# A change to a kernel

A Trainium2 kernel in raw Bass. Each change is traced through the code before it is run; then its result is given, and at the end why.

## The inputs

The reference program's inputs, by name, type and shape:

~~~text
x: float32 [8, 56, 128]
ctx_1024: float32 [8, 1500, 128]
L0_xattn_sa_ln_g: float32 [128]
L0_xattn_sa_ln_b: float32 [128]
L0_xattn_sa_in_w: float32 [384, 128]
L0_xattn_sa_in_b: float32 [384]
L0_xattn_sa_out_w: float32 [128, 128]
L0_xattn_sa_out_b: float32 [128]
L0_xattn_ca_q_ln_g: float32 [128]
L0_xattn_ca_q_ln_b: float32 [128]
L0_xattn_ca_kv_ln_g: float32 [128]
L0_xattn_ca_kv_ln_b: float32 [128]
L0_xattn_ca_in_w: float32 [384, 128]
L0_xattn_ca_in_b: float32 [384]
L0_xattn_ca_out_w: float32 [128, 128]
L0_xattn_ca_out_b: float32 [128]
L0_xattn_moe_ln_g: float32 [128]
L0_xattn_moe_ln_b: float32 [128]
L0_xattn_router_w: float32 [8, 128]
L0_xattn_router_b: float32 [8]
L0_xattn_e_fc1_w: float32 [8, 512, 128]
L0_xattn_e_fc1_b: float32 [8, 512]
L0_xattn_e_fc2_w: float32 [8, 128, 512]
L0_xattn_e_fc2_b: float32 [8, 128]
L1_xattn_Wq: float32 [128, 128]
L1_xattn_bq: float32 [128]
L1_xattn_Wk: float32 [128, 128]
L1_xattn_bk: float32 [128]
L1_xattn_Wv: float32 [128, 128]
L1_xattn_bv: float32 [128]
L1_xattn_Wo: float32 [128, 128]
L1_xattn_bo: float32 [128]
L1_xattn_ln_gamma: float32 [128]
L1_xattn_ln_beta: float32 [128]
~~~

## The kernel

This version passes the check below. Parts that the changes do not touch are left out, as marked.

~~~python
from contextlib import ExitStack
import numpy as np
import concourse.bass as bass
from concourse import mybir
ALU = mybir.AluOpType
ACT = mybir.ActivationFunctionType
AX = mybir.AxisListType
F32 = mybir.dt.float32
BF16 = mybir.dt.bfloat16
B, L, D, T = 8, 56, 128, 1500
H, DH = 16, 8
E, DFF = 8, 512
EPS = 1e-5
N = B * L
TT, TP = 4, 112
PAIRS = H // 2
PR = 2 * DH
K_PART = (0, 0, 0, 1, 1, 2)
Q_PART = (0, 1, 2, 0, 1, 0)
TERMS = len(K_PART)
SROWS = TERMS * PR
MROWS = 2
KROWS = SROWS + MROWS
PC = 2 * L
KC = 125
NCH = T // KC
STEPS = NCH
HSTEP = STEPS // 2
TPAD = KC * (NCH - 1) + 128
THIRD = T // 3
CPT = NCH // 3
VW = 9
VCOLS = 160
SCALE = float(DH) ** -0.5
TILES = PAIRS * 3
CPE = DFF // D
FC1_AHEAD = 2
PTB = 4
WB = 3
N_LN = 5
RB0, TRI0 = 3 * D, 3 * D + E
K_STEP, BACK_STEP, V_STEP, FORTH_STEP, CTX_STEP = 0, 3, 4, 7, STEPS - 3
Q2_STEP, Q1_STEP = 1, 10
START_TILES = 18
def spread_tiles(own, per):
    tiles = [(0, j) for j in range(TILES - own, TILES)] + [(1, j) for j in range(TILES)]
    assert sum(per) == len(tiles)
    return [tiles[sum(per[:k]):sum(per[:k + 1])] for k in range(STEPS)]
STEP_TILES = spread_tiles(0, (3, 3, 3, 2, 2, 2, 2, 2, 1, 1, 2, 1))
OWN_MX_STEP, NEXT_MX_STEP = 1, 6
FIRST_TILES = spread_tiles(TILES - START_TILES, (3, 3, 3, 3, 2, 2, 3, 3, 2, 2, 2, 2))
FIRST_OWN_MX_STEP, FIRST_NEXT_MX_STEP = 3, 8
SA_STEPS = B + 4
SA_PIECES = {1: (("t", 0, 0), ("t", 0, 1)), 2: (("t", 0, 2),), 3: (("k", 0, 0),), 4: (("k", 0, 1),),
             5: (("k", 0, 2),), 7: (("t", 1, 0),), 8: (("t", 1, 1),), 9: (("t", 1, 2),)}
class Unit:
    def __init__(self, s, it, c):
        self.s, self.it, self.c = s, it, c
        self.par = c % 2
        self.u = c if it is None else it * 2 + c
    def __add__(self, d):
        return Unit(self.s, self.it, self.c + d)
    def exists(self):
        return self.it is not None or 0 <= self.c < B
    def first(self):
        return self.it is None and self.c == 0
    def tiles(self, k):
        if not (self + 1).exists():
            return []
        return FIRST_TILES[k] if self.first() else STEP_TILES[k]
    def mx_steps(self):
        return (FIRST_OWN_MX_STEP, FIRST_NEXT_MX_STEP) if self.first() else (OWN_MX_STEP, NEXT_MX_STEP)
    def count(self, per, off):
        base = (B * self.s + self.c) * per + off
        return base if self.it is None else self.it * (2 * per) + base
    def pass_par_count(self, per, off):
        base = self.c // 2 * per + off
        return base if self.it is None else self.it * per + base
    def par_count(self, per, off):
        base = (B // 2 * self.s + self.c // 2) * per + off
        return base if self.it is None else self.it * per + base
def wait(eng, sem, value):
    if not isinstance(value, int) or value > 0:
        eng.wait_ge(sem, value)
def run_windows(s, window):
    for u in range(B):
        window(Unit(s, None, u))
def build_kernel(nc, x_in, ctx_in, ctxT_in, watt_in, vec_in, rows_in, rwT_in, w1T_in, w2T_in, b2_in,
                 ident_in, mask_in, out):
    with ExitStack() as ctx:
        def sb(name, shape, dt=F32):
            return ctx.enter_context(nc.sbuf_tensor(name, shape, dt))
        def sem(name):
            return ctx.enter_context(nc.semaphore(name))
        ST = ctx.enter_context(nc.psum_tensor("ST", [128, 2, 2, 512], F32))
        SM = ctx.enter_context(nc.psum_tensor("SM", [128, 2, 512], F32))
        PO = ctx.enter_context(nc.psum_tensor("PO", [128, 512], F32))
        MI = ctx.enter_context(nc.psum_tensor("MI", [128, 512], F32))
        MX = [ST[0:MROWS * 4, k % 2, 0, 4 * PC:4 * PC + L].bitcast(BF16) for k in (NEXT_MX_STEP, OWN_MX_STEP)]
        OT = ST[:, FORTH_STEP % 2, 1, 4 * PC:4 * PC + L]
# ... lines 101 to 122 left out
        qst = [sb(f"qst{i}", [KROWS, PAIRS, PC], BF16) for i in range(2)]
# ... lines 124 to 126 left out
        kst = [sb(f"kst{i}", [KROWS, PAIRS, TPAD], BF16) for i in range(2)]
# ... lines 128 to 134 left out
        PT = sb("PT", [128, PTB, 2, 4 * PC])
# ... lines 136 to 139 left out
        mxp = sb("mxp", [PC, PAIRS, 3])
# ... lines 141 to 157 left out
        rank = sb("rank", [TP, TT, E])
        top = sb("top", [TP, 3, TT])
        gates = sb("gates", [TP, TT, E])
        gT = sb("gT", [E, N])
        moe = sb("moe", [128, 4 * DFF + CPE * N])
        w1s = [moe[:, DFF * i:DFF * (i + 1)] for i in range(2)]
        w2s = [moe[:, DFF * (2 + i):DFF * (3 + i)].rearrange("f (c d) -> f c d", d=D) for i in range(2)]
        h1 = moe[:, 4 * DFF:].rearrange("f (c n) -> f c n", c=CPE)
        K_BANKS = (ST[:, 0, 0], ST[:, 0, 1], MI)
        def tile_bank(j, banks):
            if j % banks < banks - 2:
                return ST[0:PC, 1, j % banks, 0:THIRD]
            return SM[0:PC, j % 2, 0:THIRD]
        def bias_q(layer):
            return vec[:, WB * layer:WB * layer + 1]
        def bias_k(layer):
            return vec[:, WB * layer + 1:WB * layer + 2]
        def bias_v(layer):
            return vec[:, WB * layer + 2:WB * layer + 3]
        def ln_vec(n, which):
            at = 3 * WB + 2 * n + which
            return vec[:, at:at + 1]
        LN_SA, LN_CAQ, LN_CAKV, LN_MOE, LN_L1 = range(N_LN)
        X_LN = (LN_SA, LN_CAQ, LN_MOE, LN_L1)
# ... lines 182 to 211 left out
        qst_ready, sm_full, sm_red, nmx_ready, m1_ready, mparts_ready, mx_full, mx_evac = (
            sem("qst_ready"), sem("sm_full"), sem("sm_red"), sem("nmx_ready"), sem("m1_ready"),
            sem("mparts_ready"), sem("mx_full"), sem("mx_evac"))
# ... lines 215 to 227 left out
        def _(sp):
# ... lines 229 to 232 left out
            def load_ctx(n):
                if n.it is not None or n.c >= 2:
                    sp.wait_ge(xt_full, (n + -2).count(3, 3))
                src = ctx_in[bass.ds(n.u, 1)].rearrange("a (p c) d -> (a p) c d", c=NCH)
                sp.dma_start(cx[n.par][:], src).then_inc(ld_ctx[n.par], 16)
            def load_xT(n):
                sp.wait_ge(vp_full, (n + -2).count(3, 3))
                src = ctxT_in[bass.ds(n.u, 1)].rearrange("a d t -> (a d) t")
                sp.dma_start(xT[n.par][:], src).then_inc(ld_xT[n.par], 16)
# ... lines 242 to 247 left out
            def load_expert(e, j):
                sp.dma_start(w1s[j], w1T_in[bass.ds(e, 1)].rearrange("a i f -> (a i) f")).then_inc(ld_exp[j], 16)
                sp.dma_start(w2s[j], w2T_in[bass.ds(e, 1)].rearrange("a f c d -> (a f) c d")).then_inc(ld_exp[j], 16)
            def load_qall(n):
                for part, ready in enumerate((q1_ready, q2_ready, q3_ready)):
                    sp.wait_ge(ready, n + 1)
                    for t in range(TERMS):
                        if Q_PART[t] == part:
                            sp.dma_start(qall[t * PR:(t + 1) * PR], qsplit[:, part, :]).then_inc(qall_loaded, 16)
# ... lines 257 to 261 left out
            def restack(n, half):
                split = n.count(3, 3) if n.it is None else sp.to_reg(n.count(3, 3))
                if n.s or n.it is not None or n.c >= 2:
                    sp.wait_ge(st_full, (n + -2).count(STEPS, HSTEP * (half + 1)))
                sp.wait_ge(k3_done, split)
                for t in range(TERMS):
                    sp.dma_start(kst[n.par][t * PR:(t + 1) * PR, 4 * half:4 * half + 4, 0:T],
                                 ksplit[n.par][64 * half:64 * half + 64, K_PART[t], :]
                                 ).then_inc(kst_loaded[half][n.par], 16)
            def shift(n, half):
                sp.wait_ge(mx_evac, n.count(2, half + 1))
                sp.dma_start(qst[n.par][SROWS:KROWS, 4 * half:4 * half + 4, :], mrow[:, half, :]
                             ).then_inc(shift_loaded[half][n.par], 16)
            def window(n):
                if n.s == 0 and (n + 3).exists():
                    load_ctx(n + 3)
                if (n + 1).exists():
                    restack(n + 1, 1)
                shift(n, 1)
                if (n + 2).exists():
                    restack(n + 2, 0)
                if (n + 1).exists():
                    shift(n + 1, 0)
                if n.s == 1 and (n + 3).exists():
                    load_xT(n + 3)
# ... lines 287 to 318 left out
        def _(pool):
# ... lines 320 to 327 left out
            def spread_q(b):
                pool.wait_ge(sa_q, 1)
                wait(pool, sa_sm_full, b - 1)
                nc.gpsimd.tensor_tensor(
                    qbd[:, b % 2], q_sa[:, L * b:L * (b + 1)].unsqueeze(1).broadcast_to([128, H, L]),
                    mask[:, 0:H].unsqueeze(2).broadcast_to([128, H, L]), ALU.mult).then_inc(sa_qbd, 1)
            def token_rstd(n):
                pool.wait_ge(xvar_ready, n + 1)
                nc.gpsimd.tensor_tensor(xrstd[:], xvar[:], half_neg[0:TP, 0:TT], ALU.pow).then_inc(xrstd_ready, 1)
            def ctx_rstd(n):
                pool.wait_ge(cvar_ready, n.count(1, 1))
                nc.gpsimd.tensor_tensor(crstd[:], cvar[:], half_neg[0:KC, 0:NCH], ALU.pow).then_inc(crstd_ready, 1)
            def k_rest(n, i):
                wait(pool, k3_done, n.count(3, i - 2))
                pool.wait_ge(k_evac, n.count(6, 2 * i + 2))
                c = slice(THIRD * i, THIRD * (i + 1))
                nc.gpsimd.tensor_tensor(kr[:, c], kf[:, c], ksplit[n.par][:, 0, c], ALU.subtract).then_inc(kr_done, 1)
            def k_third_part(n, i):
                pool.wait_ge(k2_done, n.count(3, i + 1))
                c = slice(THIRD * i, THIRD * (i + 1))
                nc.gpsimd.tensor_tensor(ksplit[n.par][:, 2, c], kr[:, c], ksplit[n.par][:, 1, c],
                                        ALU.subtract).then_inc(k3_done, 1)
            def gates_exp():
                pool.wait_ge(gexp_in, 1)
                nc.gpsimd.tensor_tensor(gates[:], euler[:], lg[:], ALU.pow).then_inc(gexp_done, 1)
            def k_parts(n, ln_unit, between=None):
                k_rest(n, 0)
                k_rest(n, 1)
                if between is not None:
                    between()
                k_third_part(n, 0)
                k_rest(n, 2)
                k_third_part(n, 1)
                k_third_part(n, 2)
                if ln_unit is not None:
                    ctx_rstd(ln_unit)
            def ctx_normalise(n):
                pool.wait_ge(crstd_ready, n.count(1, 1))
                for i in range(3):
                    for c in range(CPT * i, CPT * (i + 1)):
                        last = nc.gpsimd.tensor_scalar(cx[n.par][:, c], cx[n.par][:, c], cmv[:, c, 0:1],
                                                       crstd[:, c:c + 1], ALU.subtract, ALU.mult)
                    last.then_inc(cn_ready, 1)
            def window(n):
                ln_unit = n + 3 if n.s == 0 and (n + 3).exists() else None
                if (n + 2).exists():
                    k_parts(n + 2, ln_unit)
                if ln_unit is not None:
                    ctx_normalise(ln_unit)
# ... lines 377 to 407 left out
        def _(act):
            def evac_sa_v():
                for i in range(2):
                    act.wait_ge(sa_vp_full, i + 1)
                    if i == 0:
                        act.wait_ge(v_ones, 1)
                    dst = vaug_sa[:, 4 * i:4 * i + 4, 0:H * VW].rearrange("k b (h c) -> k b h c", c=VW)[:, :, :, 0:DH]
                    nc.scalar.activation(dst, ST[0:L, 0, i].rearrange("k (b h c) -> k b h c", b=4, c=DH),
                                         ACT.Copy).then_inc(sa_v_evac, 1)
            def evac_xT(n, thirds=range(3)):
                for i in thirds:
                    act.wait_ge(xt_full, n.count(3, i + 1))
                    if i == 0 and (n.it is not None or n.c >= 2):
                        act.wait_ge(vp_full, (n + -2).count(3, 3))
                    nc.scalar.activation(xT[n.par][:, THIRD * i:THIRD * (i + 1)], MI[:, 0:THIRD], ACT.Identity,
                                         bias=ln_vec(LN_CAKV, 1), scale=ln_vec(LN_CAKV, 0)).then_inc(xt_evac, 1)
            def evac_k(n, i, bank=MI):
                act.wait_ge(kp_full, n.count(3, i + 1))
                if i == 0:
                    for half in range(2):
                        wait(act, kst_loaded[half][n.par], n.par_count(16 * TERMS, 0))
                wait(act, kr_done, n.count(3, i - 2))
                c = slice(THIRD * i, THIRD * (i + 1))
                nc.scalar.activation(kf[:, c], bank[:, 0:THIRD], ACT.Identity, bias=bias_k(n.s + 1)).then_inc(k_evac, 1)
                nc.scalar.activation(ksplit[n.par][:, 0, c], bank[:, 0:THIRD], ACT.Identity,
                                     bias=bias_k(n.s + 1)).then_inc(k_evac, 1)
            def evac_v(n, i):
                act.wait_ge(vp_full, n.count(3, i + 1))
                if i == 0:
                    if n.s == 0 and n.it is None and n.c < 2:
                        act.wait_ge(v_ones, 1)
                    else:
                        act.wait_ge(pv_done, (n + -2).count(STEPS, STEPS))
                dst = vaug[n.par][:, CPT * i:CPT * (i + 1), 0:H * VW].rearrange(
                    "k b (h c) -> k b h c", c=VW)[:, :, :, 0:DH]
                nc.scalar.activation(dst, MI[0:KC, :].rearrange("k (b h c) -> k b h c", b=CPT, c=DH),
                                     ACT.Copy).then_inc(v_evac, 1)
            def evac_mx(n, half):
                act.wait_ge(mx_full, n.count(2, half + 1))
                prev = n + -1
                if n.s or n.it is not None or n.c >= 1:
                    act.wait_ge(shift_loaded[half][prev.par], prev.par_count(16, 16))
                nc.scalar.activation(mrow[:, half, :], MX[half], ACT.Copy
                                     ).then_inc(mx_evac, 1)
            def exp_step(n, k):
                act.wait_ge(st_full, n.count(STEPS, k + 1))
                wait(act, pv_done, n.count(STEPS, k + 1 - PTB))
                nc.scalar.activation(PT[:, k % PTB], ST[:, k % 2, :, 0:4 * PC], ACT.Exp, scale=SCALE
                                     ).then_inc(exp_done, 1)
            def evac_po(n):
                act.wait_ge(pv_done, n.count(STEPS, STEPS))
                nc.scalar.activation(po[:], PO[:, 0:2 * PC], ACT.Copy).then_inc(po_evac, 1)
            def evac_on(n):
                act.wait_ge(ld_vec, 16)
                act.wait_ge(ont_full, n.count(1, 1))
                nc.scalar.activation(attnT[:, bass.ds(n.u * L, L)], OT, ACT.Identity,
                                     bias=bias_v(n.s + 1)).then_inc(ont_evac, 1)
# ... lines 465 to 482 left out
            def start_pass(s):
                first = Unit(s, None, 0)
                for i in range(3):
                    evac_v(first, i)
                if s == 0:
                    evac_xT(first + 2, (0, 1))
                evac_mx(first, 0)
                if s == 0:
                    evac_xT(first + 2, (2,))
            def finish_pass(s):
                last = Unit(s, None, B - 1)
                evac_po(last)
                evac_on(last)
# ... lines 496 to 502 left out
            def evac_piece(kind, unit, third):
                n = Unit(0, None, unit)
                if kind == "t":
                    evac_xT(n, (third,))
                else:
                    evac_k(n, third)
            for i in range(SA_STEPS):
# ... lines 510 to 517 left out
                if 0 <= i - 1 < B:
                    b = i - 1
                    act.wait_ge(sa_tp_full, b + 1)
                    wait(act, sa_pv, b - 1)
                    nc.scalar.activation(PT[0:L, b % 2], ST[0:L, b % 2, :, 0:4 * PC], ACT.Copy).then_inc(sa_pt, 1)
                if i < B:
                    act.wait_ge(sa_sub, i + 1)
                    nc.scalar.activation(p_sa[:, i % 2], p_sa[:, i % 2], ACT.Exp, scale=SCALE).then_inc(sa_exp, 1)
                if 0 <= i - 2 < B:
                    b = i - 2
                    act.wait_ge(sa_pv, b + 1)
                    wait(act, sa_pot, b)
                    nc.scalar.activation(po[:], PO[:, 0:2 * PC], ACT.Copy).then_inc(sa_po, 1)
                if len(pieces) > 1:
# ... lines 532 to 540 left out
            def gelus(it):
                for i in range(2 * CPE):
                    act.wait_ge(ld_vec, 16)
                    act.wait_ge(fc1_full, it * (2 * CPE) + (i + 1))
                    if not isinstance(it, int) or i >= CPE:
                        act.wait_ge(fc2_step, it * (2 * CPE) + (i + 1 - CPE))
                    c = i % CPE
                    nc.scalar.activation(h1[:, c], ST[:, c // 2, c % 2, 0:N], ACT.Gelu,
                                         bias=vec[:, bass.ds(it * (2 * CPE) + (B1_AT + i), 1)]).then_inc(gelu_done, 1)
# ... lines 550 to 558 left out
        def _(dve):
# ... lines 560 to 580 left out
            def token_gain(n):
                dve.wait_ge(lnt_full, n + 1)
                if n == 0:
                    dve.wait_ge(ld_vec, 16)
                nc.vector.tensor_scalar(hT[:], SM[:, 0, 0:N], ln_vec(X_LN[n], 0), ln_vec(X_LN[n], 1),
                                        ALU.mult, ALU.add).then_inc(hT_ready, 1)
            def split_q(n):
                dve.wait_ge(qp_full, n + 1)
                if n:
                    dve.wait_ge(qall_loaded, 16 * TERMS * n)
                nc.vector.tensor_scalar(qf[:], SM[:, 0, 0:N], bias_q(n + 1), None, ALU.add).then_inc(qf_ready, 1)
                dve.wait_ge(qf_ready, n + 1)
                nc.vector.tensor_copy(qsplit[:, 0], qf[:]).then_inc(q1_ready, 1)
# ... lines 594 to 599 left out
            def ctx_stats(n, chunks):
                if chunks[0] == 0:
                    dve.wait_ge(ld_ctx[n.par], n.par_count(16, 16))
                for c in chunks:
                    last = nc.vector.bn_stats(cstat[:, c], cx[n.par][:, c])
                if chunks[-1] == NCH - 1:
                    last.then_inc(cstat_ready, 1)
            def ctx_aggregate(n):
                for c in range(NCH):
                    last = nc.vector.bn_aggr(cmv[:, c], cstat[:, c])
                last.then_inc(cmv_ready, 1)
                dve.wait_ge(cmv_ready, n.count(1, 1))
                nc.vector.tensor_scalar(cvar[:], cmv[:, :, 1], EPS, None, ALU.add).then_inc(cvar_ready, 1)
            def ctx_normalise(n, thirds=range(3)):
                dve.wait_ge(crstd_ready, n.count(1, 1))
                for i in thirds:
                    for c in range(CPT * i, CPT * (i + 1)):
                        last = nc.vector.tensor_scalar(cx[n.par][:, c], cx[n.par][:, c], cmv[:, c, 0:1],
                                                       crstd[:, c:c + 1], ALU.subtract, ALU.mult)
                    last.then_inc(cn_ready, 1)
            def k_second_part(n, i):
                dve.wait_ge(kr_done, n.count(3, i + 1))
                c = slice(THIRD * i, THIRD * (i + 1))
                nc.vector.tensor_copy(ksplit[n.par][:, 1, c], kr[:, c]).then_inc(k2_done, 1)
            def reduce_tile(n, j, banks=2):
                dve.wait_ge(sm_full, n.count(TILES, j + 1))
                nc.vector.tensor_reduce(mxp[:, j // 3, j % 3:j % 3 + 1], tile_bank(j, banks), AX.X,
                                        ALU.max).then_inc(sm_red, 1)
            def max_parts(n, half):
                dve.wait_ge(sm_red, n.count(TILES, TILES // 2 * (half + 1)))
                nc.vector.tensor_reduce(nmx[:], mxp[:, 4 * half:4 * half + 4], AX.X, ALU.max, negate=True
                                        ).then_inc(nmx_ready, 1)
                wait(dve, mx_full, n.count(2, half))
                dve.wait_ge(nmx_ready, n.count(2, half + 1))
                nc.vector.tensor_copy(mparts[:, 0], nmx[:]).then_inc(m1_ready, 1)
                dve.wait_ge(m1_ready, n.count(2, half + 1))
                nc.vector.tensor_tensor(mparts[:, 1], nmx[:], mparts[:, 0], ALU.subtract).then_inc(mparts_ready, 1)
            def place_q(n, half):
                if n.it is None and n.c == 0 and half == 0:
                    dve.wait_ge(qall_loaded, 16 * TERMS * (n.s + 1))
                if n.s or n.it is not None or n.c >= 2:
                    dve.wait_ge(st_full, (n + -2).count(STEPS, HSTEP * (half + 1)))
                pairs = slice(4 * half, 4 * half + 4)
                for hh in range(2):
                    last = nc.vector.tensor_scalar(
                        qst[n.par][0:SROWS, pairs, L * hh:L * (hh + 1)], qall[:, pairs, bass.ds(n.u * L, L)],
                        mask[0:SROWS, H + hh:H + hh + 1], None, ALU.mult)
                last.then_inc(qst_ready, 1)
            def normalise(bank, full, rden_sem, done, full_at, rden_at, par):
                dve.wait_ge(full, full_at)
                heads = bank[0:L].rearrange("q (h x) -> q h x", x=32)
                nc.vector.reciprocal(rden[:], heads[:, :, DH]).then_inc(rden_sem, 1)
                dve.wait_ge(rden_sem, rden_at)
                nc.vector.tensor_tensor(on[:, par], heads[:, :, 0:DH],
                                        rden[:].unsqueeze(2).broadcast_to([L, H, DH]), ALU.mult).then_inc(done, 1)
            def normalise_unit(n):
                normalise(MI, pot_full, rden_ready, norm_done, n.count(1, 1), n.count(1, 1), n.par)
            def add_projection(n):
                dve.wait_ge(op_full, n + 1)
                nc.vector.tensor_tensor(xt[:], xt[:], PO[0:TP, :].rearrange("p (t d) -> p t d", t=TT), ALU.add
                                        ).then_inc(x_added, 1)
            def window(n):
                nxt, k_unit = n + 1, n + 2
                ln_unit = n + 3 if n.s == 0 and (n + 3).exists() else None
                if not nxt.exists():
                    max_parts(n, 1)
                for k in range(STEPS):
                    tiles = n.tiles(k)
                    if tiles:
                        if k == 5 and ln_unit is not None:
                            dve.wait_ge(cstat_ready, ln_unit.count(1, 1))
                        reduce_tile(n + tiles[0][0], tiles[0][1])
                        if k == 0 and not n.first():
                            max_parts(n, 1)
                    if k == BACK_STEP and (n + -1).exists():
                        normalise_unit(n + -1)
                    if nxt.exists():
                        if k == Q2_STEP:
                            place_q(nxt, 1)
                        if k == Q1_STEP and k_unit.exists():
                            place_q(k_unit, 0)
                        for ahead, j in tiles[1:]:
                            reduce_tile(n + ahead, j)
                            if not ahead and j == TILES - 1:
                                max_parts(n, 1)
                        if (1, TILES // 2 - 1) in tiles:
                            max_parts(nxt, 0)
                    if 0 <= k - K_STEP - 1 < 3 and k_unit.exists():
                        k_second_part(k_unit, k - K_STEP - 1)
                    if ln_unit is not None:
                        if k in (1, 2, 3, 4):
                            ctx_stats(ln_unit, range(3 * (k - 1), 3 * k))
                        if k == 5:
                            if ln_unit.it is not None or ln_unit.c > 3:
                                dve.wait_ge(cn_ready, (ln_unit + -1).count(3, 3))
                            ctx_aggregate(ln_unit)
# ... lines 696 to 711 left out
            for i in range(SA_STEPS):
                if i < B:
                    dve.wait_ge(sa_sm_full, i + 1)
                    wait(dve, sa_sub, i)
                    scores = SM[0:PC, 0, 0:N].rearrange("q (p k) -> q p k", p=PAIRS)
                    nc.vector.tensor_reduce(nmx_sa[:], scores, AX.X, ALU.max, negate=True).then_inc(sa_max, 1)
                    dve.wait_ge(sa_max, i + 1)
                    wait(dve, sa_tp_full, i - 1)
                    nc.vector.tensor_tensor(p_sa[:, i % 2], scores,
                                            nmx_sa[:].unsqueeze(2).broadcast_to([PC, PAIRS, L]), ALU.add
# ... lines 722 to 763 left out
            for w in range(4):
                last = nc.vector.scalar_tensor_tensor(out=wt[:, 1, w], in0=wt[:, 0, w], scalar=gam[:, w:w + 1],
                                                      in1=watt[:, 2, w], op0=ALU.mult, op1=ALU.subtract)
            last.then_inc(tern3, 1)
            dve.wait_ge(tern3, 1)
            nc.vector.tensor_tensor(watt[:, 2], watt[:, 2], wt[:, 1], ALU.add).then_inc(wq_ready, 1)
            def start_pass(s):
                first = Unit(s, None, 0)
                place_q(first, 0)
                for j in range(START_TILES):
                    reduce_tile(first, j, banks=4)
                    if j == 3:
                        place_q(first, 1)
                    if j == START_TILES - 2:
                        place_q(first + 1, 0)
                    if j in (1, 4, 7):
                        k_second_part(first + 1, j // 3)
                    if j == TILES // 2 - 1:
                        max_parts(first, 0)
            def finish_pass(s):
                normalise_unit(Unit(s, None, B - 1))
                add_projection(s + 1)
            start_pass(0)
            run_windows(0, window)
            finish_pass(0)
            v0 = Unit(1, None, 0)
            token_ln(2)
            token_gain(2)
            k_second_part(v0, 0)
            dve.wait_ge(ld_rows, 48)
            dve.wait_ge(rt_full, 1)
# ... lines 795 to 802 left out
            nc.vector.tensor_tensor(cmp[:, 1], other, mine, ALU.is_equal)
            nc.vector.tensor_reduce(top[:, 0], lg[:], AX.X, ALU.max).then_inc(cmp_ready, 1)
            dve.wait_ge(cmp_ready, 1)
            eq = cmp[:, 1].rearrange("p t e f -> p t (e f)")
# ... lines 807 to 819 left out
            dve.wait_ge(gate_step, 1)
            nc.vector.tensor_reduce(top[:, 1], gates[:], AX.X, ALU.add).then_inc(gate_step, 1)
            dve.wait_ge(gate_step, 2)
            nc.vector.reciprocal(top[:, 2], top[:, 1]).then_inc(gate_step, 1)
# ... lines 824 to 828 left out
            def add_experts(it):
                for j in range(2):
                    dve.wait_ge(fc2_step, it * (2 * CPE) + (j + 1) * CPE)
                    wait(dve, expert_added, it * 2 + j)
                    for t in range(TT):
                        last = nc.vector.scalar_tensor_tensor(
                            out=xt[:, t], in0=SM[0:TP, j, D * t:D * (t + 1)], scalar=gates[:, t, bass.ds(it * 2 + j, 1)],
                            in1=xt[:, t], op0=ALU.mult, op1=ALU.add)
                    last.then_inc(expert_added, 1)
# ... lines 838 to 855 left out
        def _(pe):
            mm = nc.tensor.matmul
            def misc_free(prev):
                if prev is not None:
                    pe.wait_ge(*prev)
            def transpose_tokens(n):
                pe.wait_ge(xn_ready, n + 1)
                for t in range(TT):
                    last = nc.tensor.transpose(SM[:, 0, TP * t:TP * (t + 1)], xn[:, t], ident[0:TP, 0:TP])
                last.then_inc(lnt_full, 1)
            def project_q(n, ln):
                pe.wait_ge(hT_ready, ln + 1)
                mm(SM[:, 0, 0:N], watt[:, n + 1, 0], hT[:], start=True, stop=True).then_inc(qp_full, 1)
            def project_out(n, done):
                pe.wait_ge(*done)
                for t in range(TT):
                    tile = PO[0:TP, D * t:D * (t + 1)]
                    mm(tile, attnT[:, TP * t:TP * (t + 1)], watt[:, n, 3], start=True, stop=False)
                    last = mm(tile, ones_row[:], rows[0:1, D * n:D * (n + 1)], start=False, stop=True)
                last.then_inc(op_full, 1)
            def transpose_ctx(n, i, prev):
                misc_free(prev)
                pe.wait_ge(cn_ready, n.count(3, i + 1))
                for c in range(CPT):
                    last = nc.tensor.transpose(MI[:, KC * c:KC * (c + 1)], cx[n.par][:, CPT * i + c],
                                               ident[0:KC, 0:KC])
                last.then_inc(xt_full, 1)
                return xt_evac, n.count(3, i + 1)
            def project_k(n, i, prev, bank=MI):
                misc_free(prev)
                if n.s == 0:
                    pe.wait_ge(xt_evac, n.count(3, i + 1))
                else:
                    pe.wait_ge(ld_xT[n.par], n.pass_par_count(16, 16))
                mm(bank[:, 0:THIRD], watt[:, n.s + 1, 1], xT[n.par][:, THIRD * i:THIRD * (i + 1)],
                   start=True, stop=True).then_inc(kp_full, 1)
                return k_evac, n.count(6, 2 * i + 2)
            def project_v(n, i, prev):
                misc_free(prev)
                if i == 0 and n.s == 0:
                    pe.wait_ge(xt_evac, n.count(3, 3))
                for c in range(CPT):
                    at = KC * (CPT * i + c)
                    last = mm(MI[0:KC, D * c:D * (c + 1)], xT[n.par][:, at:at + KC], watt[:, n.s + 1, 2],
                              start=True, stop=True)
                last.then_inc(vp_full, 1)
                return v_evac, n.count(3, i + 1)
            def project_k_apart(n, prev):
                for i in range(3):
                    last = project_k(n, i, prev, K_BANKS[i])
                return last
            def transpose_max(n, half):
                if n.first() and n.s == 0 and half == 0:
                    pe.wait_ge(identb_ready, 1)
                pe.wait_ge(mparts_ready, n.count(2, half + 1))
                nc.tensor.transpose(MX[half], mparts[:].rearrange("q m p -> q (m p)"),
                                    identb[0:PC, 0:PC]).then_inc(mx_full, 1)
            def transpose_po(bank):
                for half in range(2):
                    for hh in range(2):
                        at = 256 * half + (128 - VW) * hh
                        last = mm(bank[0:L, at:at + 128], po[:, PC * half + L * hh:PC * half + L * (hh + 1)],
                                  ident[:], start=True, stop=True, skip_group_check=True)
                return last
            def output_back(n, prev):
                misc_free(prev)
                pe.wait_ge(po_evac, n.count(1, 1))
                transpose_po(MI).then_inc(pot_full, 1)
                return norm_done, n.count(1, 1)
            def output_forth(n):
                pe.wait_ge(norm_done, n.count(1, 1))
                mm(OT, on[:, n.par].rearrange("q h d -> q (h d)"), ident[0:L, 0:L], start=True, stop=True
                   ).then_inc(ont_full, 1)
            def scores(n, k):
                half = k // HSTEP
                if k % HSTEP == 0:
                    pe.wait_ge(shift_loaded[half][n.par], n.par_count(16, 16))
                wait(pe, exp_done, n.count(STEPS, k - 1))
                for cc in range(2):
                    at = KC * (2 * (k % HSTEP) + cc)
                    for p in range(4):
                        last = mm(ST[:, k % 2, cc, PC * p:PC * (p + 1)], kst[n.par][:, 4 * half + p, at:at + 128],
                                  qst[n.par][:, 4 * half + p], start=True, stop=True)
                last.then_inc(st_full, 1)
                own_mx, next_mx = n.mx_steps()
                if k == own_mx:
                    transpose_max(n, 1)
                if k == next_mx and (n + 1).exists():
                    transpose_max(n + 1, 0)
                if k == FORTH_STEP and (n + -1).exists():
                    output_forth(n + -1)
            def max_tile(n, j, banks=2):
                if j == 0:
                    pe.wait_ge(qst_ready, n.count(2, 1))
                    pe.wait_ge(kst_loaded[0][n.par], n.par_count(16 * TERMS, 16 * TERMS))
                if j == TILES // 2:
                    pe.wait_ge(qst_ready, n.count(2, 2))
                    pe.wait_ge(kst_loaded[1][n.par], n.par_count(16 * TERMS, 16 * TERMS))
                wait(pe, sm_red, n.count(TILES, j + 1 - banks))
                at = THIRD * (j % 3)
                mm(tile_bank(j, banks), qst[n.par][0:SROWS, j // 3], kst[n.par][0:SROWS, j // 3, at:at + THIRD],
                   start=True, stop=True).then_inc(sm_full, 1)
            def values(n, k):
                half = k // HSTEP
                pe.wait_ge(exp_done, n.count(STEPS, k + 1))
                if k == 0:
                    wait(pe, po_evac, n.count(1, 0))
                if k < HSTEP:
                    pe.wait_ge(v_evac, n.count(3, (2 * k + 1) // CPT + 1))
                for cc in range(2):
                    c = 2 * (k % HSTEP) + cc
                    for p in range(4):
                        at = 2 * VW * (4 * half + p)
                        last = mm(PO[32 * p:32 * p + 32, PC * half:PC * (half + 1)], vaug[n.par][:, c, at:at + 32],
                                  PT[0:KC, k % PTB, cc, PC * p:PC * (p + 1)], start=(k == 0 and cc == 0),
                                  stop=(k % HSTEP == HSTEP - 1 and cc == 1), skip_group_check=True)
                last.then_inc(pv_done, 1)
            def window(n):
                nxt, k_unit, prv = n + 1, n + 2, n + -1
                ln_unit = n + 3 if n.s == 0 and (n + 3).exists() else None
                if n.s == 0 and k_unit.exists():
                    prev = (xt_evac, k_unit.count(3, 3))
                else:
                    prev = (v_evac, n.count(3, 3))
                for k in range(STEPS):
                    scores(n, k)
                    tiles = [(n + ahead, j) for ahead, j in n.tiles(k)]
                    if tiles:
                        max_tile(*tiles[0])
                    if k % 2 == 0 and (k or prv.exists()):
                        of = n if k else prv
                        values(of, (k - 2) % STEPS)
                        values(of, (k - 1) % STEPS)
                    for tile in tiles[1:-1]:
                        max_tile(*tile)
                    if 0 <= k - K_STEP < 3 and k_unit.exists():
                        prev = project_k(k_unit, k - K_STEP, prev)
                    if k == BACK_STEP and prv.exists():
                        prev = output_back(prv, prev)
                    if 0 <= k - V_STEP < 3 and nxt.exists():
                        prev = project_v(nxt, k - V_STEP, prev)
                    if 0 <= k - CTX_STEP < 3 and ln_unit is not None:
                        prev = transpose_ctx(ln_unit, k - CTX_STEP, prev)
                    if len(tiles) > 1:
                        max_tile(*tiles[-1])
                return prev
            u0, u1 = Unit(0, None, 0), Unit(0, None, 1)
            pe.wait_ge(ld_x, 32)
            transpose_tokens(0)
            pe.wait_ge(ld_w, 16)
            pe.wait_ge(hT_ready, 1)
            mm(MI[:, 0:N], watt[:, 0, 0], hT[:], start=True, stop=True).then_inc(sa_qp_full, 1)
            mm(PO[:, 0:N], watt[:, 0, 1], hT[:], start=True, stop=True).then_inc(sa_kp_full, 1)
            for i in range(2):
                for c in range(4):
                    b = 4 * i + c
                    last = mm(ST[0:L, 0, i, D * c:D * (c + 1)], hT[:, L * b:L * (b + 1)], watt[:, 0, 2],
                              start=True, stop=True)
                last.then_inc(sa_vp_full, 1)
            pe.wait_ge(sa_q, 1)
            pe.wait_ge(wabs_ready, 1)
            pe.wait_ge(padded, 1)
            mm(MI[:, 0:4], mean_w[:], wabs[:], start=True, stop=True).then_inc(gam_full, 1)
            prev = (gam_ready, 1)
            def piece(kind, unit, third, prev):
                n = Unit(0, None, unit)
                if kind == "t":
                    return transpose_ctx(n, third, prev)
                return project_k(n, third, prev)
            for i in range(SA_STEPS):
                pieces = SA_PIECES.get(i, ())
                if i < B:
                    pe.wait_ge(sa_qbd, i + 1)
                    if i == 0:
                        pe.wait_ge(sa_k, 1)
                    wait(pe, sa_sub, i)
                    for p in range(PAIRS):
                        last = mm(SM[0:PC, 0, L * p:L * (p + 1)],
# ... lines 1034 to 1038 left out
                if 0 <= i - 1 < B:
                    b = i - 1
                    pe.wait_ge(sa_exp, b + 1)
                    if b == 0:
                        pe.wait_ge(sa_v_evac, 2)
                    wait(pe, sa_pt, b - 1)
                    for p in range(PAIRS):
                        last = nc.tensor.transpose(ST[0:L, b % 2, p // 4, PC * (p % 4):PC * (p % 4 + 1)],
# ... lines 1047 to 1057 left out
                if 0 <= i - 2 < B:
                    b = i - 2
                    pe.wait_ge(sa_pt, b + 1)
                    if b == 0:
                        pe.wait_ge(sa_k, 1)
                    wait(pe, sa_po, b)
                    for p in range(PAIRS):
                        half, q = p // 4, p % 4
# ... lines 1066 to 1072 left out
                if 0 <= i - 3 < B:
                    b = i - 3
                    pe.wait_ge(sa_po, b + 1)
                    wait(pe, sa_norm, b)
                    transpose_po(SM[:, 1]).then_inc(sa_pot, 1)
            pe.wait_ge(ld_rows, 48)
            project_out(0, (sa_att, B))
            prev = project_k_apart(u1, prev)
            transpose_tokens(1)
            pe.wait_ge(padded, 1)
            pe.wait_ge(ld_ones, 32)
            project_q(0, 1)
            def start_pass(s, prev):
                first = Unit(s, None, 0)
                for j in range(START_TILES):
                    max_tile(first, j, banks=4)
                    if j in (1, 4, 7):
                        prev = project_v(first, j // 3, prev)
                    if s == 0 and j in (10, 13, 16):
                        prev = transpose_ctx(first + 2, (10, 13, 16).index(j), prev)
                    if j == TILES // 2 + 3:
                        transpose_max(first, 0)
            def finish_pass(s):
                last = Unit(s, None, B - 1)
                k_unit = Unit(1, None, 0) if s == 0 else None
                values(last, STEPS - 2)
                values(last, STEPS - 1)
                if k_unit:
                    pe.wait_ge(wq_ready, 1)
                    project_k(k_unit, 0, None, K_BANKS[0])
                prev = output_back(last, (v_evac, last.count(3, 3)))
                if k_unit:
                    project_k(k_unit, 1, None, K_BANKS[1])
                output_forth(last)
                if k_unit:
                    prev = project_k(k_unit, 2, prev, K_BANKS[2])
                return prev
# ... lines 1110 to 1119 left out
            def transpose_gates():
                pe.wait_ge(gates_ready, 1)
                for t in range(TT):
                    last = nc.tensor.transpose(MI[0:E, TP * t:TP * (t + 1)], gates[:, t], ident[0:TP, 0:TP])
                last.then_inc(gt_full, 1)
            def experts(it):
                def fc1(i):
                    j, c = i // CPE, i % CPE
                    if c == 0:
                        pe.wait_ge(ld_exp[j], it * 32 + 32)
                    if not isinstance(it, int) or i >= CPE:
                        pe.wait_ge(gelu_done, it * (2 * CPE) + (i + 1 - CPE))
                    mm(ST[:, c // 2, c % 2, 0:N], w1s[j][:, D * c:D * (c + 1)], hT[:], start=True, stop=True
                       ).then_inc(fc1_full, 1)
                def fc2(i):
                    j, c = i // CPE, i % CPE
                    pe.wait_ge(gelu_done, it * (2 * CPE) + (i + 1))
                    if i == 0 and isinstance(it, int):
                        pe.wait_ge(lg_ready, 1)
                    if c == 0 and not isinstance(it, int):
                        pe.wait_ge(expert_added, it * 2 + (j - 1))
                    for t in range(TT):
                        last = mm(SM[0:TP, j, D * t:D * (t + 1)], h1[:, c, TP * t:TP * (t + 1)], w2s[j][:, c],
                                  start=(c == 0 and t == 0), stop=(c == CPE - 1), skip_group_check=True)
                    last.then_inc(fc2_step, 1)
# ... lines 1145 to 1168 left out
def _orders():
    n = np.arange(D)
    q_order = (n % PAIRS) * PR + n // PAIRS
    k_order = ((n // 64) * 4 + n % 4) * PR + n % 64 // 4
    half, member, pair, dim = n // 64, n // 32 % 2, n // 8 % 4, n % 8
    o_order = (8 * half + 2 * pair + member) * DH + dim
    return q_order, k_order, o_order
def kernel(**inputs):
# ... lines 1177 to 1181 left out
    def attention(wq, wk, wv, wo, k_order):
        return np.stack([wq.T[:, q_order], wk.T[:, k_order], wv.T, wo.T[o_order]])
# ... lines 1184 to 1195 left out
    before = np.tril(np.ones((E, E), np.float32), -1)
# ... lines 1197 to 1214 left out
    for name, array in arrays.items():
        feeds[f"in_{name}"] = np.ascontiguousarray(array)
        args.append(nc.dram_tensor(f"in_{name}", array.shape, F32, kind="ExternalInput").ap())
    args.append(nc.dram_tensor("out_x", (N, D), F32, kind="ExternalOutput").ap())
# ... lines 1219 to 1222 left out
~~~

## The check

Each version is built for the chip and then run in the instruction-level simulator with its race detector on. The run must end, and the outputs must be finite and agree with the reference within bounds. A version can fail by a data race, a semaphore race, a deadlock, NaN or inf, wrong values, a read of memory that it has not written, or a refusal by the build. The simulator fills memory that was never written with NaN and refuses most reads of bytes that still belong to an earlier tile.

## Change 1, to the kernel above

~~~diff
--- before.py
+++ after.py
@@ -41,15 +41,16 @@
 RB0, TRI0 = 3 * D, 3 * D + E
 K_STEP, BACK_STEP, V_STEP, FORTH_STEP, CTX_STEP = 0, 3, 4, 7, STEPS - 3
 Q2_STEP, Q1_STEP = 1, 10
-START_TILES = 18
-def spread_tiles(own, per):
-    tiles = [(0, j) for j in range(TILES - own, TILES)] + [(1, j) for j in range(TILES)]
-    assert sum(per) == len(tiles)
-    return [tiles[sum(per[:k]):sum(per[:k + 1])] for k in range(STEPS)]
-STEP_TILES = spread_tiles(0, (3, 3, 3, 2, 2, 2, 2, 2, 1, 1, 2, 1))
-OWN_MX_STEP, NEXT_MX_STEP = 1, 6
-FIRST_TILES = spread_tiles(TILES - START_TILES, (3, 3, 3, 3, 2, 2, 3, 3, 2, 2, 2, 2))
-FIRST_OWN_MX_STEP, FIRST_NEXT_MX_STEP = 3, 8
+MAXES = TILES // 2
+START_MAXES = 9
+def spread_maxes(own, per):
+    maxes = [(0, j) for j in range(MAXES - own, MAXES)] + [(1, j) for j in range(MAXES)]
+    assert sum(per) == len(maxes)
+    return [maxes[sum(per[:k]):sum(per[:k + 1])] for k in range(STEPS)]
+STEP_MAXES = spread_maxes(0, (1,) * STEPS)
+OWN_MX_STEP, NEXT_MX_STEP = 1, 7
+FIRST_MAXES = spread_maxes(MAXES - START_MAXES, (2, 2, 1, 1, 1, 1, 1, 1, 1, 1, 2, 1))
+FIRST_OWN_MX_STEP, FIRST_NEXT_MX_STEP = 3, 9
 SA_STEPS = B + 4
 SA_PIECES = {1: (("t", 0, 0), ("t", 0, 1)), 2: (("t", 0, 2),), 3: (("k", 0, 0),), 4: (("k", 0, 1),),
              5: (("k", 0, 2),), 7: (("t", 1, 0),), 8: (("t", 1, 1),), 9: (("t", 1, 2),)}
@@ -64,10 +65,10 @@
         return self.it is not None or 0 <= self.c < B
     def first(self):
         return self.it is None and self.c == 0
-    def tiles(self, k):
+    def maxes(self, k):
         if not (self + 1).exists():
             return []
-        return FIRST_TILES[k] if self.first() else STEP_TILES[k]
+        return FIRST_MAXES[k] if self.first() else STEP_MAXES[k]
     def mx_steps(self):
         return (FIRST_OWN_MX_STEP, FIRST_NEXT_MX_STEP) if self.first() else (OWN_MX_STEP, NEXT_MX_STEP)
     def count(self, per, off):
@@ -164,10 +165,10 @@
         w2s = [moe[:, DFF * (2 + i):DFF * (3 + i)].rearrange("f (c d) -> f c d", d=D) for i in range(2)]
         h1 = moe[:, 4 * DFF:].rearrange("f (c n) -> f c n", c=CPE)
         K_BANKS = (ST[:, 0, 0], ST[:, 0, 1], MI)
-        def tile_bank(j, banks):
-            if j % banks < banks - 2:
-                return ST[0:PC, 1, j % banks, 0:THIRD]
-            return SM[0:PC, j % 2, 0:THIRD]
+        def max_banks(j, pairs):
+            if j % pairs < pairs - 1:
+                return ST[0:PC, 1, :, 0:THIRD]
+            return SM[0:PC, :, 0:THIRD]
         def bias_q(layer):
             return vec[:, WB * layer:WB * layer + 1]
         def bias_k(layer):
@@ -621,12 +622,12 @@
                 dve.wait_ge(kr_done, n.count(3, i + 1))
                 c = slice(THIRD * i, THIRD * (i + 1))
                 nc.vector.tensor_copy(ksplit[n.par][:, 1, c], kr[:, c]).then_inc(k2_done, 1)
-            def reduce_tile(n, j, banks=2):
-                dve.wait_ge(sm_full, n.count(TILES, j + 1))
-                nc.vector.tensor_reduce(mxp[:, j // 3, j % 3:j % 3 + 1], tile_bank(j, banks), AX.X,
-                                        ALU.max).then_inc(sm_red, 1)
+            def reduce_maxes(n, j, pairs=1):
+                dve.wait_ge(sm_full, n.count(MAXES, j + 1))
+                nc.vector.tensor_reduce(mxp[:].rearrange("q p i -> q (p i)")[:, 2 * j:2 * j + 2],
+                                        max_banks(j, pairs), AX.X, ALU.max).then_inc(sm_red, 1)
             def max_parts(n, half):
-                dve.wait_ge(sm_red, n.count(TILES, TILES // 2 * (half + 1)))
+                dve.wait_ge(sm_red, n.count(MAXES, MAXES // 2 * (half + 1)))
                 nc.vector.tensor_reduce(nmx[:], mxp[:, 4 * half:4 * half + 4], AX.X, ALU.max, negate=True
                                         ).then_inc(nmx_ready, 1)
                 wait(dve, mx_full, n.count(2, half))
@@ -664,13 +665,17 @@
                 if not nxt.exists():
                     max_parts(n, 1)
                 for k in range(STEPS):
-                    tiles = n.tiles(k)
-                    if tiles:
+                    maxes = n.maxes(k)
+                    if maxes:
                         if k == 5 and ln_unit is not None:
                             dve.wait_ge(cstat_ready, ln_unit.count(1, 1))
-                        reduce_tile(n + tiles[0][0], tiles[0][1])
+                        reduce_maxes(n + maxes[0][0], maxes[0][1])
                         if k == 0 and not n.first():
                             max_parts(n, 1)
+                        if maxes[0] == (0, MAXES - 1):
+                            max_parts(n, 1)
+                        if maxes[0] == (1, MAXES // 2 - 1):
+                            max_parts(nxt, 0)
                     if k == BACK_STEP and (n + -1).exists():
                         normalise_unit(n + -1)
                     if nxt.exists():
@@ -678,12 +683,8 @@
                             place_q(nxt, 1)
                         if k == Q1_STEP and k_unit.exists():
                             place_q(k_unit, 0)
-                        for ahead, j in tiles[1:]:
-                            reduce_tile(n + ahead, j)
-                            if not ahead and j == TILES - 1:
-                                max_parts(n, 1)
-                        if (1, TILES // 2 - 1) in tiles:
-                            max_parts(nxt, 0)
+                        for ahead, j in maxes[1:]:
+                            reduce_maxes(n + ahead, j)
                     if 0 <= k - K_STEP - 1 < 3 and k_unit.exists():
                         k_second_part(k_unit, k - K_STEP - 1)
                     if ln_unit is not None:
@@ -770,15 +771,15 @@
             def start_pass(s):
                 first = Unit(s, None, 0)
                 place_q(first, 0)
-                for j in range(START_TILES):
-                    reduce_tile(first, j, banks=4)
-                    if j == 3:
+                for j in range(START_MAXES):
+                    reduce_maxes(first, j, pairs=2)
+                    if j == 1:
                         place_q(first, 1)
-                    if j == START_TILES - 2:
+                    if j == START_MAXES - 1:
                         place_q(first + 1, 0)
-                    if j in (1, 4, 7):
-                        k_second_part(first + 1, j // 3)
-                    if j == TILES // 2 - 1:
+                    if j in (0, 2, 3):
+                        k_second_part(first + 1, (0, 2, 3).index(j))
+                    if j == MAXES // 2 - 1:
                         max_parts(first, 0)
             def finish_pass(s):
                 normalise_unit(Unit(s, None, B - 1))
@@ -944,17 +945,19 @@
                     transpose_max(n + 1, 0)
                 if k == FORTH_STEP and (n + -1).exists():
                     output_forth(n + -1)
-            def max_tile(n, j, banks=2):
+            def max_tiles(n, j, pairs=1):
                 if j == 0:
                     pe.wait_ge(qst_ready, n.count(2, 1))
                     pe.wait_ge(kst_loaded[0][n.par], n.par_count(16 * TERMS, 16 * TERMS))
-                if j == TILES // 2:
+                if j == MAXES // 2:
                     pe.wait_ge(qst_ready, n.count(2, 2))
                     pe.wait_ge(kst_loaded[1][n.par], n.par_count(16 * TERMS, 16 * TERMS))
-                wait(pe, sm_red, n.count(TILES, j + 1 - banks))
-                at = THIRD * (j % 3)
-                mm(tile_bank(j, banks), qst[n.par][0:SROWS, j // 3], kst[n.par][0:SROWS, j // 3, at:at + THIRD],
-                   start=True, stop=True).then_inc(sm_full, 1)
+                wait(pe, sm_red, n.count(MAXES, j + 1 - pairs))
+                for i in range(2):
+                    p, at = (2 * j + i) // 3, THIRD * ((2 * j + i) % 3)
+                    last = mm(max_banks(j, pairs)[:, i], qst[n.par][0:SROWS, p], kst[n.par][0:SROWS, p, at:at + THIRD],
+                              start=True, stop=True)
+                last.then_inc(sm_full, 1)
             def values(n, k):
                 half = k // HSTEP
                 pe.wait_ge(exp_done, n.count(STEPS, k + 1))
@@ -979,15 +982,13 @@
                     prev = (v_evac, n.count(3, 3))
                 for k in range(STEPS):
                     scores(n, k)
-                    tiles = [(n + ahead, j) for ahead, j in n.tiles(k)]
-                    if tiles:
-                        max_tile(*tiles[0])
+                    maxes = [(n + ahead, j) for ahead, j in n.maxes(k)]
+                    if maxes:
+                        max_tiles(*maxes[0])
                     if k % 2 == 0 and (k or prv.exists()):
                         of = n if k else prv
                         values(of, (k - 2) % STEPS)
                         values(of, (k - 1) % STEPS)
-                    for tile in tiles[1:-1]:
-                        max_tile(*tile)
                     if 0 <= k - K_STEP < 3 and k_unit.exists():
                         prev = project_k(k_unit, k - K_STEP, prev)
                     if k == BACK_STEP and prv.exists():
@@ -996,8 +997,8 @@
                         prev = project_v(nxt, k - V_STEP, prev)
                     if 0 <= k - CTX_STEP < 3 and ln_unit is not None:
                         prev = transpose_ctx(ln_unit, k - CTX_STEP, prev)
-                    if len(tiles) > 1:
-                        max_tile(*tiles[-1])
+                    if len(maxes) > 1:
+                        max_tiles(*maxes[1])
                 return prev
             u0, u1 = Unit(0, None, 0), Unit(0, None, 1)
             pe.wait_ge(ld_x, 32)
@@ -1084,13 +1085,13 @@
             project_q(0, 1)
             def start_pass(s, prev):
                 first = Unit(s, None, 0)
-                for j in range(START_TILES):
-                    max_tile(first, j, banks=4)
-                    if j in (1, 4, 7):
-                        prev = project_v(first, j // 3, prev)
-                    if s == 0 and j in (10, 13, 16):
-                        prev = transpose_ctx(first + 2, (10, 13, 16).index(j), prev)
-                    if j == TILES // 2 + 3:
+                for j in range(START_MAXES):
+                    max_tiles(first, j, pairs=2)
+                    if j in (0, 2, 3):
+                        prev = project_v(first, (0, 2, 3).index(j), prev)
+                    if s == 0 and j in (5, 6, 8):
+                        prev = transpose_ctx(first + 2, (5, 6, 8).index(j), prev)
+                    if j == MAXES // 2 + 1:
                         transpose_max(first, 0)
             def finish_pass(s):
                 last = Unit(s, None, B - 1)
~~~

### Trace

1. The diff in order.
   - Constants: `TILES` (24) single tiles become `MAXES = TILES // 2` (12) double tiles. `START_MAXES = 9`, and the schedules become `STEP_MAXES` and `FIRST_MAXES`. `NEXT_MX_STEP` goes 6 to 7 and `FIRST_NEXT_MX_STEP` 8 to 9.
   - `Unit.maxes` replaces `Unit.tiles`.
   - `max_banks` returns two banks, `ST[0:PC, 1, :, 0:THIRD]` or `SM[0:PC, :, 0:THIRD]`.
   - `reduce_maxes` on the Vector engine reads two banks, writes two `mxp` columns and raises `sm_red` by 1. `max_parts` counts in `MAXES`.
   - Vector window: the two `max_parts` calls move to the first entry of a step.
   - Vector `start_pass`: 9 trips, with new positions for `place_q`, `k_second_part` and `max_parts`.
   - PE `max_tiles`: two matmuls and one `sm_full`.
   - PE window: the middle loop is removed and the second entry comes last.
   - PE `start_pass`: `project_v` at 0, 2, 3, `transpose_ctx` at 5, 6, 8, `transpose_max(first, 0)` at j = 7.

2. Schedules. `FIRST_MAXES` has own = 12 - 9 = 3, so 3 + 12 = 15 entries; 2+2+1·8+2+1 = 15. `STEP_MAXES` has 12 entries over 12 steps. Both asserts hold. In the first window, k=0 holds (0,9),(0,10); k=1 holds (0,11),(1,0); k=6 holds (1,5); k=9 holds (1,8); k=10 holds (1,9),(1,10); k=11 holds (1,11). No step has more than two entries, so removing `tiles[1:-1]` loses nothing.

3. Indices. Entry j covers old tiles 2j and 2j+1. For j=0: p=0, at=0 and 500. For j=1: tile 2 is p=0, at=1000, and tile 3 is p=1, at=0. For j=11: tiles 22 and 23, p=7, at=500 and 1000. The reduce writes columns 2j, 2j+1 of the flat `mxp`, which are the same tiles. Its input is [112, 2, 500] and its output [112, 2]; each matmul stays in one bank at 500 fp32 columns.

4. Window semaphores. With `pairs=1`, entry j waits `sm_red` for all entries before it, so SM is free when rewritten. `max_parts(n, 1)` in the first window follows (0,11) at k=1 and is used at PE step 3. `max_parts(nxt, 0)` follows (1,5) at k=6, used at 9. A regular unit has (1,5) at k=5, used at 7. Entry (1,6) needs `place_q(nxt, 1)`, issued at k=1. No cycle shows here.

5. Is `mxp` overwritten early? At k=0 of a regular window `reduce_maxes(nxt, 0)` writes flat columns 0 and 1 before `max_parts(n, 1)` reads pairs 4 to 7, columns 12 to 23. These are disjoint.

6. Where does MX now live? `MX = [ST[0:MROWS * 4, k % 2, 0, 4 * PC:4 * PC + L].bitcast(BF16) for k in (NEXT_MX_STEP, OWN_MX_STEP)]`. Before, 6 % 2 = 0 placed `MX[0]` in `ST[:, 0, 0]`. After, 7 % 2 = 1 places it in `ST[0:8, 1, 0, 448:504]`, the same place as `MX[1]` (1 % 2 = 1). The first-window steps 3 and 9 are both odd, so in the windows the parity agrees with the scores buffer. The `MX` line itself is not in the diff; its value moves through the constant.

7. Do the start-pass tiles touch that bank? `max_banks(j, 2)` for even j is `ST[0:PC, 1, :, 0:THIRD]`, columns 0 to 499 of banks `ST[.,1,0]` and `ST[.,1,1]`. `MX[0]` lies in partitions 0 to 7, columns 448 to 503 of `ST[.,1,0]`. Columns 448 to 499 overlap, and the bank and quadrant are the same.

8. PE order in `start_pass(0)` near the end: `max_tiles` j=5 (SM), `transpose_ctx` 0, j=6 (ST), `transpose_ctx` 1, j=7 (SM), `transpose_max(first, 0)`, j=8 (ST), `transpose_ctx` 2. Waits: j=7 waits `sm_red` >= 7+1-2 = 6, so reduces 0 to 5 are complete. The transpose waits `mparts_ready` >= 1.

9. Vector order there: reduce 5, then `if j == MAXES // 2 - 1: max_parts(first, 0)`, then `reduce_maxes(first, 6)`. `mparts_ready` = 1 therefore comes before reduce 6 in program order, and proves only reduces 0 to 5.

10. Can anything hold the transpose until reduce 6 has read its banks? That would need `sm_red` >= 7, which PE first asks for at j=8, after the transpose. `transpose_ctx` waits only on `cn_ready` and the MI chain (`v_evac`, then `xt_evac`), raised by GpSimd, Vector normalising work and ACT. None of these is an increment after reduce 6. On the Vector side, `max_parts` half 0 waits `mx_full` for 0, which is no wait, and reduce 6 waits `sm_full` >= 7, met by matmul 6. So the transpose's write to `ST[0:8, 1, 0, 448:504]` and reduce 6's read of `ST[0:112, 1, :, 0:500]` are unordered. Both become ready once `mparts_ready` is 1. The Trainium skill's PSUM page says two engines on one bank and quadrant at once collide and return wrong reads. Here the bytes overlap as well, so a transpose that wins would alter scores of entry 6.

11. Is the second neighbour ordered? Matmul j=8 rewrites `ST[0:112, 1, 0, 0:500]` after `sm_red` >= 7 only. `evac_mx(first, 0)` on ACT reads `MX[0]` after `mx_full` >= 1, and raises `mx_evac`, which PE does not await before j=8. That is another unordered pair: the matmul could overwrite the transposed maxima before they are copied to `mrow`.

12. Did the old form have this? It transposed at j = 15 into `ST[:, 0, 0]`, while starting tiles used `ST[:, 1]` and SM. The banks were disjoint, so the parity change is what creates the overlap.

13. Hand-over to the window: entry 8 is in `ST[:,1]`. Entry 9 waits `sm_red` >= 9 before `scores(n, 1)` writes `ST[:,1]`, so that part is ordered. `OT` is `ST[:, 1, 1, 448:504]`, another bank than MX, even though both are written at k=7 now.

14. Does ACT order block PE at j=8? `evac_xT` thirds 0 and 1 precede `evac_mx`, and third 2 follows, matching transposes 5, 6, 8 around 7. `transpose_ctx` 2 waits only for the second evacuation. No deadlock is seen. ACT window lines are left out and are not needed for the finding.

15. Weighing. The unordered pair of step 10 is present on every build, in the first start pass, and is met before any output. Step 11 adds a second pair. Wrong values could follow, but the race comes first. The forecast is a data race on the bank of `MX[0]`.

Verdict before the run: it fails with a data race (chance of passing: 4 in 100).

### Result

The version failed with a data race.

~~~text
PsumBankConflict: PSUM bank conflict (core 0): PE WRITE(ST) and the earlier DVE READ(ST) both use PSUM bank 2, partitions 0-31, and nothing orders them: the earlier instruction is DVE instruction #219 and engine PE is only synchronized with DVE instructions through #218.
Prior Instruction I-2514 : DVE TensorReduce wait:S[sm_full]>=7 out=[dt.float32@mxp_set+12:[[24, 112], [1, 2]]] in=[dt.float32@ST_set+1024:[[2048, 112], [512, 2], [1, 500]]] op=AluOpType.max axis=AxisListType.X  update:S[sm_red]++1
Current Instruction I-4113 :  PE Matmult wait:S[mparts_ready]>=1 out=[dt.bfloat16@ST_set+2944:[[4096, 8], [1, 112]]] in=[dt.bfloat16@identb_set:[[128, 112], [1, 112]], dt.bfloat16@mparts_set:[[8, 112], [1, 8]]] start_tensor_calc=True stop_tensor_calc=True is_transpose=True tile_size=(128, 32) tile_position=(0, 0)  update:S[mx_full]++1
~~~

## Trying a fix

Steps 6 and 10 found this. Matmult I-4113 is `transpose_max(first, 0)`, writing `MX[0]`; TensorReduce I-2514 is reduce 6, waiting `sm_full` >= 7. Bank 2 is `ST[:, 1, 0]`. Even `NEXT_MX_STEP` and `FIRST_NEXT_MX_STEP` restore disjoint `ST[:, 0, 0]`, also removing step 11's pair.

~~~diff
--- before.py
+++ after.py
@@ -49,7 +49,7 @@
     return [maxes[sum(per[:k]):sum(per[:k + 1])] for k in range(STEPS)]
 STEP_MAXES = spread_maxes(0, (1,) * STEPS)
-OWN_MX_STEP, NEXT_MX_STEP = 1, 7
+OWN_MX_STEP, NEXT_MX_STEP = 1, 6
 FIRST_MAXES = spread_maxes(MAXES - START_MAXES, (2, 2, 1, 1, 1, 1, 1, 1, 1, 1, 2, 1))
-FIRST_OWN_MX_STEP, FIRST_NEXT_MX_STEP = 3, 9
+FIRST_OWN_MX_STEP, FIRST_NEXT_MX_STEP = 3, 8
 SA_STEPS = B + 4
 SA_PIECES = {1: (("t", 0, 0), ("t", 0, 1)), 2: (("t", 0, 2),), 3: (("k", 0, 0),), 4: (("k", 0, 1),),
~~~

`MX[0]` leaves the bank of the starting double tiles, and both step numbers share its parity. Entry (1,5) is reduced at step 5 before the transpose at 6, or at 6 before 8 in the first window, so no wait cycle appears. `scores(first, 0)` rewrites the bank only after `shift_loaded`, which follows `mx_evac`. The left-out ACT window likely follows `mx_steps()`. A second fault hidden in the double-tile schedule remains the main risk. Chance of passing: 88 in 100.

The patched version passed the check.

The run confirms that the two even constants close the reported race. It tests both constants together, so neither alone, and it was not on a chip. By the printed `MX` line only `NEXT_MX_STEP` chooses the bank; `FIRST_NEXT_MX_STEP` keeps the first window's transpose on the same parity. The patch cures the fault: `MX[0]` sits in another bank, with no wait added. It gives up the change's later transposes, at 7 and 9. Waits in `start_pass`, before the transpose for reduce 6 and before entry 8 for `mx_evac`, are another place, but they add order.

## Why change 1 failed

The rule comes from the Trainium skill's page on PSUM: accesses by two engines need ordering by bank and quadrant. Before the change, an even `NEXT_MX_STEP` kept `MX[0]` out of every start-pass tile's bank, so no wait was needed. A chip could be harmed: if the TensorE write and the VectorE read meet there in time, the chip raises an error and the read can be spoiled, and here columns 448 to 499 also overlap.

The trace in hindsight. The forecast of the trace was right. Step 10 decided it, resting on steps 6, 7 and 9. The result settles the doubt whether `transpose_ctx` waits could order reduce 6, although some producers of `cn_ready` are left out.

Step 14 is false where it says `transpose_ctx` 2 "waits only for the second evacuation": the code also has `pe.wait_ge(cn_ready, n.count(3, i + 1))`, as step 10 states.

The second fault, in step 11, follows from the printed code, but no run reported it. The patched version does not have it, since matmul 8 and `MX[0]` no longer share a bank there.

To carry over. When a step constant changes, look for buffers chosen from it by `% 2`, and check the new bank against every reader and writer there in the start phase too, not only in the steady loop. PSUM needs ordering by bank and quadrant between engines.
